# A change to a kernel

A Trainium2 kernel in raw Bass. Each change is traced through the code before it is run; then its result is given, and at the end why.

## The inputs

The reference program's inputs, by name, type and shape:

~~~text
L0_attn_h: float32 [8, 512, 256]
L0_attn_W0: float32 [256, 768]
L0_attn_W1: float32 [256, 768]
L0_ffn_centroids: float32 [8, 256]
L0_ffn_gamma: float32 [8, 256]
L0_ffn_beta: float32 [8, 256]
L0_ffn_W1: float32 [8, 1024, 256]
L0_ffn_b1: float32 [8, 1024]
L0_ffn_W2: float32 [8, 256, 1024]
L0_ffn_b2: float32 [8, 256]
L1_attn_xw: float32 [256]
L1_attn_rW: float32 [256, 256]
L1_attn_kW: float32 [256, 256]
L1_attn_vW: float32 [256, 256]
L1_attn_gW: float32 [256, 256]
L1_attn_r_la: float32 [64, 256]
L1_attn_r_lb: float32 [256, 64]
L1_attn_r_ll: float32 [256]
L1_attn_k_la: float32 [64, 256]
L1_attn_k_lb: float32 [256, 64]
L1_attn_k_ll: float32 [256]
L1_attn_v_la: float32 [64, 256]
L1_attn_v_lb: float32 [256, 64]
L1_attn_v_ll: float32 [256]
L1_attn_g_la: float32 [64, 256]
L1_attn_g_lb: float32 [256, 64]
L1_attn_g_ll: float32 [256]
L1_attn_d_la: float32 [64, 256]
L1_attn_d_lb: float32 [256, 64]
L1_attn_d_ll: float32 [256]
L1_attn_ln_w: float32 [16]
L1_attn_ln_b: float32 [16]
L1_attn_oW: float32 [256, 256]
L1_attn_init_state: float32 [16, 16, 16]
L1_attn_u: float32 [256]
L1_ffn_w_ln1: float32 [256]
L1_ffn_Wq: float32 [256, 1024]
L1_ffn_Wkva: float32 [256, 64]
L1_ffn_Wkvb: float32 [32, 512]
L1_ffn_Wo: float32 [1024, 256]
L1_ffn_w_ln2: float32 [256]
L1_ffn_Wgate: float32 [256, 8]
L1_ffn_expert_bias: float32 [8]
L1_ffn_Wg: float32 [8, 256, 128]
L1_ffn_Wu: float32 [8, 256, 128]
L1_ffn_Wd: float32 [8, 128, 256]
L1_ffn_sWg: float32 [1, 256, 128]
L1_ffn_sWu: float32 [1, 256, 128]
L1_ffn_sWd: float32 [1, 128, 256]
~~~

## The kernel

This version passes the check below. Parts that the changes do not touch are left out, as marked.

~~~python
from contextlib import ExitStack
import concourse.bass as bass
import numpy as np
from concourse import mybir
F32 = mybir.dt.float32
BF16 = mybir.dt.bfloat16
I32 = mybir.dt.int32
U32 = mybir.dt.uint32
ALU = mybir.AluOpType
ACT = mybir.ActivationFunctionType
X = mybir.AxisListType.X
P = 128
B, T, D = 8, 512, 256
NT = T // P
KD = D // P
# ... lines 16 to 18 left out
ROW = D + 1
# ... lines 20 to 25 left out
NH, ND, RD = 16, 32, 32
LORA = 64
# ... lines 28 to 30 left out
for _name, _n in (("ident", P), ("before", P), ("ones", P), ("iota", E), ("slot", SLOTS),
                  ("red", HD // 4 * 32), ("spread", P), ("mean", P), ("mask", P),
                  ("cos", T), ("sin", T)):
    if _name == "red":
        NCONST_A = _at
# ... lines 36 to 42 left out
def constants():
    c = np.zeros((P, NCONST), np.float32)
    def put(name, a):
        at, n = CONST[name]
# ... lines 47 to 67 left out
    put("mask", np.where(p[None, :] > p[:, None], -1e30, 0.0))
# ... lines 69 to 71 left out
    for base in (ND, ND + 64):
# ... lines 73 to 79 left out
    def __init__(self, tensor, at=0):
        self.tensor, self.at = tensor, at
# ... lines 82 to 108 left out
def phase_a(nc, io, dram, mem, spare, const, bank, w1s, w2s, pos_all, tile_expert, ffn_loaded):
    with ExitStack() as ctx:
        def sem(name):
            return ctx.enter_context(nc.semaphore("a_" + name))
# ... lines 113 to 136 left out
        weights_in, weights1_in = sem("weights_in"), sem("weights1_in")
# ... lines 138 to 168 left out
        h_rows = io["L0_attn_h"].rearrange("b t d -> (b t) d")
# ... lines 170 to 174 left out
        def _(sp):
            def load_x(b):
                sp.dma_start(rows_of(b), h_rows[b * T:(b + 1) * T, :].rearrange("(i p) d -> p i d", p=P)).then_inc(x_in[b], 16)
            def expert_weights(e):
                sp.dma_start(w1s[:, e * KD * F:(e + 1) * KD * F].rearrange("p (k f) -> p k f", k=KD),
                             io["W1T"][e * D:(e + 1) * D, :].rearrange("(k p) f -> p k f", p=P)).then_inc(ffn_loaded, 16)
                sp.dma_start(w2s[:, (E - 1 - e) * FC * D:(E - e) * FC * D].rearrange("p (k f) -> p k f", k=FC),
                             io["W2T"][e * F:(e + 1) * F, :].rearrange("(k p) f -> p k f", p=P)).then_inc(ffn_loaded, 16)
            load_x(0)
            sp.dma_start(const, io["const"][:, 0:NCONST_A]).then_inc(const_in, 16)
            sp.dma_start(gru_w[0], io["L0_attn_W0"].rearrange("(k p) n -> p k n", p=P)).then_inc(weights_in, 16)
            sp.dma_start(cent, io["centT"].rearrange("(k p) n -> p k n", p=P)).then_inc(weights_in, 16)
            load_x(1)
            sp.dma_start(gru_w[1], io["L0_attn_W1"].rearrange("(k p) n -> p k n", p=P)).then_inc(weights1_in, 16)
            sp.wait_ge(zeros_set, 1)
            for b in range(B - 1):
# ... lines 191 to 194 left out
                for z in range(6):
                    sp.dma_start(dram["sorted"][(6 * b + z) * P:(6 * b + z + 1) * P, :], zeros).then_inc(zeroed, 16)
# ... lines 197 to 202 left out
        def _(pe):
            ident = const[:, 0:P]
# ... lines 205 to 244 left out
            def ranks():
                pe.wait_ge(chain, 4)
                oh = onehot.rearrange("p t e -> p (t e)")
                for n, name in enumerate(("before", "ones")):
                    at = CONST[name][0]
                    last = nc.tensor.matmul(bank[6 + n][:, 0:TILES * E], const[:, at:at + P], oh, start=True, stop=True)
# ... lines 251 to 253 left out
            pe.wait_ge(weights_in, 32)
# ... lines 255 to 281 left out
        def _(act):
            def copy_in(b):
                if b >= 2:
                    act.wait_ge(kept_h, UNIT_AT[b - 2, 1] + 1)
                for k in range(KD):
                    act.wait_ge(xn_turned, KD * b + k + 1)
                    nc.scalar.activation(h0[b % 2][:, k, :], bank[6 + k][:, :], ACT.Copy).then_inc(h0_done, 1)
            def unit(b, u):
# ... lines 290 to 293 left out
                for x, (q, scale) in enumerate(((0, 1.0), (1, 1.0), (1, -1.0), (2, 1.0), (2, -1.0))):
                    nc.scalar.activation(sig[n % 2][x], bank[3 * (n % 2) + q][:, :], ACT.Sigmoid, scale=scale).then_inc(gru_sig, 1)
            def store(b):
                if b:
                    act.wait_ge(s_stored, 16 * b)
                for half in range(2):
                    act.wait_ge(s_turned, 2 * b + half + 1)
                    nc.scalar.activation(s_tok[:, 2 * half:2 * half + 2, :],
                                         bank[6 + half][:, :].rearrange("p (i d) -> p i d", i=2), ACT.Copy).then_inc(s_out, 1)
                act.wait_ge(s_out, 2 * b + 2)
                act.dma_start(dram["s"][b * T:(b + 1) * T, :].rearrange("(i p) d -> p i d", p=P), s_tok).then_inc(s_stored, 16)
# ... lines 305 to 328 left out
        def _(v):
# ... lines 330 to 383 left out
            def hottest():
# ... lines 385 to 390 left out
                iota = const[:, CONST["iota"][0]:CONST["iota"][0] + E].rearrange("p (o e) -> p o e", o=1).broadcast_to([P, TILES, E])
# ... lines 392 to 398 left out
            def positions():
# ... lines 400 to 402 left out
                one = const[:, CONST["ones"][0]:CONST["ones"][0] + TILES]
# ... lines 404 to 430 left out
                slot = const[:, CONST["slot"][0]:CONST["slot"][0] + SLOTS].rearrange("p (t o) -> p t o", o=1).broadcast_to([P, SLOTS, E])
# ... lines 432 to 462 left out
        def _(g):
# ... lines 464 to 489 left out
            for t in range(TILES):
                g.indirect_dma_start(out=dram["sorted"][:, :],
# ... lines 492 to 494 left out
def phase_b(nc, io, dram, mem, const, bank, w1s, w2s, tile_expert, ffn_loaded, loads, weights_in):
    with ExitStack() as ctx:
        def sem(name):
            return ctx.enter_context(nc.semaphore("b_" + name))
# ... lines 499 to 543 left out
        def _(sp):
            for dst, name in ((gamma, "gammaT"), (beta, "betaT"), (b1, "b1T")):
                sp.dma_start(dst, io[name][:, :]).then_inc(small_in, 16)
            def load_b2(k, u):
                e = expert_of(sp, k)
                sp.dma_start(b2[u], io["b2row"][:, bass.ds(e * D, D)].broadcast_to([P, D])).then_inc(b2_in[u], 16)
            for k in range(RING):
                sp.dma_start(xs[k], dram["sorted"][k * P:(k + 1) * P, :]).then_inc(xs_in[k], 16)
            for k in range(RING):
                load_b2(k, k)
            for dst, src in loads:
                sp.dma_start(dst, src).then_inc(weights_in, 16)
            def store(k, u):
                sp.wait_ge(g_done, k + 1 + 2)
                sp.dma_start(dram["g"][bass.ds(k * P, P), :], g_sb[u]).then_inc(g_stored[u], 16)
            with sp.Fori(0, ROUNDS) as j:
                for u in range(RING):
                    k = RING * j + u
                    store(k, u)
                    sp.dma_start(xs[u], dram["sorted"][bass.ds((k + RING) * P, P), :]).then_inc(xs_in[u], 16)
# ... lines 564 to 571 left out
        def _(pe):
            ident = const[:, 0:P]
# ... lines 574 to 612 left out
        def _(act):
# ... lines 614 to 616 left out
            def bring(k, u):
# ... lines 618 to 620 left out
                nc.scalar.activation(w1_now[u % 2][:, 0, :], w1s[:, bass.ds(e * KD * F, F)], ACT.Copy).then_inc(w1_left, 1)
# ... lines 622 to 723 left out
PAIRS = NH // 2
HGROUP = 4
GROUPS = NH // HGROUP
PSTEPS = PAIRS * NT
STEPS = NH * NT
GSTEPS = 2 * NT
CHUNKS = GROUPS * NT
# ... lines 731 to 745 left out
    steps, at = [[] for _ in range(LAG)], 0
# ... lines 747 to 756 left out
        self.at = {name: n for n, (name, _) in enumerate(table)}
# ... lines 758 to 772 left out
SECOND = 10320 + KD - HD * P // 2 + KD * 64 - NH * ND
# ... lines 774 to 790 left out
def second_weights(top, io):
    w = {"tail": top.take(NCONST - NCONST_A), "vecs": top.take(io["vecs"].shape[1]), "la_w": top.take(KD, 5 * LORA),
         "lb_w": top.take(3, D), "rkvg_w": {x: top.take(KD, D) for x in "rkvg"}, "kva_w": top.take(KD, 2 * (ND + RD)),
         "q_w": top.take(KD, NH * 64), "o_w": top.take(KD, D),
         "wo_w": top.take(NH // HGROUP, D), "gate_w": top.take(KD, ME), "gate_b": top.take(ME)}
    loads = [(w["tail"], io["const"][:, NCONST_A:NCONST]), (w["vecs"], io["vecs"][:, :]),
             (w["lb_w"], io["lbT"].rearrange("(g p) n -> p g n", p=P)),
             (w["wo_w"], io["Wo"].rearrange("(g p) n -> p g n", p=P)), (w["gate_b"], io["gate_b"][:, :].broadcast_to([P, ME]))]
    for dst, name in ([(w["la_w"], "laT"), (w["kva_w"], "kva2"), (w["q_w"], "L1_ffn_Wq"), (w["o_w"], "oWT"),
                       (w["gate_w"], "L1_ffn_Wgate")] + [(w["rkvg_w"][x], x + "WT") for x in "rkvg"]):
        loads.append((dst, io[name].rearrange("(k p) n -> p k n", p=P)))
    return w, loads
def phase_c(nc, io, dram, mem, const, psum, bank, pos_all, second, second_loads, weights_in, out):
    with ExitStack() as ctx:
        def sem(name):
            return ctx.enter_context(nc.semaphore("c_" + name))
# ... lines 807 to 809 left out
        tail, vecs, la_w, lb_w, rkvg_w, q_w, kva_w, o_w, wo_w, gate_w, gate_b = (
            second[x] for x in "tail vecs la_w lb_w rkvg_w q_w kva_w o_w wo_w gate_w gate_b".split())
# ... lines 812 to 815 left out
        spread, mean_m, mask, cos, sin = (table(x) for x in ("spread", "mean", "mask", "cos", "sin"))
        VEC = {}
        at = 0
# ... lines 819 to 825 left out
        mask_b = mem.take(P // 2).bitcast(BF16)
        ident_b = mem.take(P // 2).bitcast(BF16)
# ... lines 828 to 840 left out
        lat_tok = mem.take(NT, ND)
        turned_at = mem.at
        turned = [mem.take(NT, T) for _ in range(HGROUP)]
# ... lines 844 to 846 left out
        var_eps, rstd, ssq, rms = mem.take(NT), mem.take(NT), mem.take(NT), mem.take(NT)
        neg_half = mem.take(NT)
        idx = mem.take(NT).bitcast(U32)
        waste = mem.take(NT)
        eps_d, root = mem.take(NT), mem.take(NT)
        logits = mem.take(NT, ME)
        route = [mem.take(NT, ME) for _ in range(4)]
        routs = [mem.take(NT) for _ in range(6)]
        xb = mem.take(NT, D)
        xbT = mem.take(KD, T)
        acc = mem.take(NT, D)
        y = mem.take(KD, T)
        early = Arena(mem.tensor, turned_at)
        x_in, s_in, g_in = early.take(NT, D), early.take(NT, D), early.take(NT, D)
        xnT, dxT, lerp = early.take(KD, T), early.take(KD, T), early.take(KD, T)
        mix = {x: early.take(KD, T) for x in "vk"}
        mix["g"] = lerp
        for x, old in (("d", x_in), ("r", g_in)):
            mix[x] = old.rearrange("p i d -> p (i d)").rearrange("p (k t) -> p k t", k=KD)
        early = Arena(mem.tensor, probs_at)
        th = [early.take(T) for _ in range(3)]
        silu_g = [th[0], th[1]]
        hid = [th[2], early.take(T)]
        early = Arena(mem.tensor, prods_at)
        shuf = [early.take(T) for _ in range(2)]
        early = Arena(mem.tensor, qT_at)
        qn_w, kvb_w = early.take(GROUPS, D), early.take(GROUPS, ND)
# ... lines 874 to 880 stand in the diff
        copy_in = [sem(f"copy_in{i}") for i in range(COPIES)]
        moe_in = sem("moe_in")
        stored = sem("stored")
        made = sem("made")
        made2 = sem("made2")
        a_read, v_read = sem("a_read"), sem("v_read")
        a_read2, v_read2 = sem("a_read2"), sem("v_read2")
        x2_step = sem("x2_step")
        var_done, rstd_done = sem("var_done"), sem("rstd_done")
        xn_done, ssq_done, ms_done, rms_done, xb_done = (sem(x) for x in ("xn_done", "ssq_done", "ms_done", "rms_done", "xb_done"))
        dx_step, lerp_done = sem("dx_step"), sem("lerp_done")
        mixed = sem("mixed")
        w_step = sem("w_step")
        turned_q = sem("turned_q")
        rope_step, rope_mul, rope_dve, pool_set = sem("rope_step"), sem("rope_mul"), sem("rope_dve"), sem("pool_set")
        init_in = [sem(f"init_in{i}") for i in range(STATES)]
        v_out = sem("v_out")
        last_mm, last_read = sem("last_mm"), sem("last_read")
        ruk_done = sem("ruk_done")
        bonus_done = sem("bonus_done")
        (s_mm, s_max, s_exp, s_inv, inv_wide, s_turn, s_keep, kv_done, scan_done, prod_done, red_mm, y_read, pv_mm, inv_mm, y_raw,
         y_out) = (sem(x) for x in ("score_mm", "max", "exp", "rowinv", "inv_wide", "turn", "keep", "kv", "scan", "prod",
                                    "red", "y_read", "pv_mm", "inv_mm", "y_raw", "y_out"))
        sq_done, inv_done, ln_step, o_done = (sem(x) for x in ("sq", "inv", "ln_step", "o_done"))
        gsilu = sem("gsilu")
        ssq2_done, ms2_done, rms2_done, xc_done = (sem(x) for x in ("ssq2", "ms2", "rms2", "xc"))
        top_step, comb_in, comb_out, comb_done = sem("top_step"), sem("comb_in"), sem("comb_out"), sem("comb_done")
# ... lines 908 to 922 stand in the diff
                sp.dma_start(x_in, x_rows[bass.ds(b * T, T), :].rearrange("(i p) d -> p i d", p=P)).then_inc(x_loaded, 16)
                sp.dma_start(s_in, dram["s"][bass.ds(b * T, T), :].rearrange("(i p) d -> p i d", p=P)).then_inc(x_loaded, 16)
# ... lines 925 to 930 stand in the diff
                sp.dma_start(eu_w[e], wu.rearrange("(k p) n -> p k n", p=P)).then_inc(moe_in, 16)
                sp.dma_start(ed_w[e], wd).then_inc(moe_in, 16)
            def copy_value(b, n):
                m, at = n // HD, rho(0, n % HD)
                sp.wait_ge(kv_done, UNITS * b + n + 1)
                sp.dma_start(copies[n % COPIES],
                             dram["v"][m, at:at + HG, :].unsqueeze(0).broadcast_to([HD, HG, T])
                             ).then_inc(copy_in[n % COPIES], 16)
            def first_column(b, n):
                if n >= STATES:
                    sp.wait_ge(prod_done, UNITS * b + n - STATES + 1)
                sp.dma_start(state[n % STATES][:, 0:1], VEC["init"][:, n:n + 1]).then_inc(init_in[n % STATES], 16)
            def sequence(b, first, last):
                for m in range(KD):
                    sp.wait_ge(a_read, pre.read(b, f"pr_v{m}"))
                    sp.dma_start(dram["v"][m], proj["v"][:, m, :]).then_inc(v_out, 16)
                for n in range(STATES - 1):
                    first_column(b, n)
                sp.wait_ge(v_out, 16 * KD * b + 16 * KD)
                first_column(b, STATES - 1)
                for n in range(UNITS):
                    copy_value(b, n)
                    if n > STATES:
                        first_column(b, n - 1)
                    if n == 2 * COPIES and not first:
                        store_sequence(b - 1)
                    if n == EARLY + COPIES and not last:
# ... lines 958 to 965 left out
            sp.wait_ge(x_loaded, 32 * B)
            sp.wait_ge(stored, 16 * B + 16)
        @block.tensor
        def _(pe):
            ident = const[:, 0:P]
# ... lines 971 to 976 left out
            def product(b, name, pairs, rows=slice(0, P)):
                begin(b, name, pre, pre_read)
                dst = bank[pre.bank(name)]
                for n, (w, x) in enumerate(pairs):
                    last = nc.tensor.matmul(dst[rows, :], w, x, start=(n == 0), stop=(n == len(pairs) - 1))
                last.then_inc(made, 1)
            def turn(dst, src, name, b, table, sems, signal):
                begin(b, name, table, sems)
                for i in range(NT):
                    last = nc.tensor.transpose(dst[:, i * P:(i + 1) * P], src(i), ident)
                last.then_inc(signal, 1)
            def lora_b(b, x, name, th_tile):
                g, r0 = PAIR[x]
                for m in range(KD):
                    product(b, f"lb_{name}{m}", [(lb_w[r0:r0 + LORA, g, m * P:(m + 1) * P], th_tile[r0:r0 + LORA, :])])
            def lora_pair(b, x, z, th_tile):
                for m in range(KD):
                    for name in (f"lb_{x}{m}", f"lb_{z}{m}"):
                        begin(b, name, pre, pre_read)
                    for y in (x, z):
                        g, r0 = PAIR[y]
                        last = nc.tensor.matmul(bank[pre.bank(f"lb_{y}{m}")][:, :], lb_w[r0:r0 + LORA, g, m * P:(m + 1) * P],
                                                th_tile[r0:r0 + LORA, :], start=True, stop=True)
                    last.then_inc(made, 2)
            def project(b, x):
                src = mix[x]
                pe.wait_ge(mixed, 10 * b + 2 * MIX_ORDER.index(x) + 2)
                for m in range(KD):
# ... lines 1005 to 1022 stand in the diff
                if i < LAG:
                    pe.wait_ge(v_read, pre.read(b, ("q3", "q5")[i]))
                if qt == 0:
                    pe.wait_ge(turned_q, 9 * b + (p + 2))
                if i >= LAG:
                    pe.wait_ge(s_exp, STEPS * b + 2 * (i - LAG) + 2)
                for half in range(2):
                    rows = slice(64 * half, 64 * half + 64)
                    nc.tensor.matmul(bank[2 * (i % LAG) + half][:, 0:n], qT[rows, p, qt * P:(qt + 1) * P], ckvT[rows, 0:n],
                                     start=True, stop=False)
                for half in range(2):
                    last = nc.tensor.matmul(bank[2 * (i % LAG) + half][:, qt * P:n], ident_b, mask_b, start=False, stop=True)
                last.then_inc(s_mm, 1)
            def turn_probs(b, i):
                qt = i % NT
                if i == 0:
                    pe.wait_ge(v_read, pre.read(b, "q7"))
                for half in range(2):
                    s = 2 * i + half
                    pe.wait_ge(s_exp, STEPS * b + (s + 1))
                    if s >= 2:
                        pe.wait_ge(s_keep, STEPS * b + (s - 1))
                    for kt in range(qt + 1):
                        last = nc.tensor.transpose(bank[5 + half][:, kt * P:(kt + 1) * P], probs[s % PROBS][:, kt * P:(kt + 1) * P], ident)
                    last.then_inc(s_turn, 1)
            def reduce_state(b, g):
# ... lines 1049 to 1057 left out
            def spread_inverse(b, g):
                pe.wait_ge(inv_wide, GROUPS * b + (g + 1))
                if g < GROUPS - 1:
                    pe.wait_ge(y_raw, GROUPS * b + (g + 1))
                else:
                    pe.wait_ge(s_exp, STEPS * b + STEPS)
                for qt in range(NT):
                    last = nc.tensor.matmul(bank[7 if g < GROUPS - 1 else INV_BANK][:, qt * P:(qt + 1) * P], row_inv_wide[:, qt, :], ident,
                                            start=True, stop=True)
                last.then_inc(inv_mm, 1)
            def weigh_values(b, g, qt):
                pe.wait_ge(s_keep, STEPS * b + 2 * (GSTEPS * g + NT + qt + 1))
                if qt == 0:
                    if g:
                        pe.wait_ge(y_out, GROUPS * b + g)
                    else:
                        pe.wait_ge(a_read, pre.read(b, "lat"))
                cols = slice(qt * P, (qt + 1) * P)
                for kt in range(qt + 1):
                    for i in range(HGROUP):
# ... lines 1078 to 1100 left out
            def before_attention(b, ended):
                pe.wait_ge(lerp_done, b + 1)
                def lora_a(name, at, n):
                    product(b, "la_" + name, [(la_w[:, k, at * LORA:(at + n) * LORA], lerp[:, k, :]) for k in range(KD)],
                            rows=slice(0, n * LORA))
# ... lines 1106 to 1116 left out
                product(b, "la_dd", [(la_w[:, k, 4 * LORA:5 * LORA], mix["d"][:, k, :]) for k in range(KD)],
                        rows=slice(LORA, 2 * LORA))
# ... lines 1119 to 1134 left out
                for name in QKV:
# ... lines 1136 to 1140 left out
                    elif name == "lat":
                        pe.wait_ge(turned_q, 9 * b + 1)
                        begin(b, name, pre, pre_read)
                        for kt in range(NT):
                            last = nc.tensor.matmul(bank[pre.bank(name)][:, kt * ND:(kt + 1) * ND], ckvT[0:ND, kt * P:(kt + 1) * P],
                                                    ident[0:ND, 0:ND], start=True, stop=True)
# ... lines 1147 to 1150 left out
            full = slice(None), slice(0, T)
# ... lines 1152 to 1156 left out
            def by_tokens(b, name, tiles, lhs, rhs, n):
                result(b, name, [((slice(None), slice((i % 2) * D, (i % 2 + 1) * D)), lhs(i, c), rhs(c), c == 0, c == n - 1)
                              for i in tiles for c in range(n)], bank[post.bank(name)])
            def attention(b):
                def wo(half, odd, groups):
                    dst = bank[post.bank(f"wo{half}")]
                    i = 2 * half + odd
                    for c in groups:
                        last = nc.tensor.matmul(dst[:, odd * D:(odd + 1) * D], yT[c][:, i * P:(i + 1) * P], wo_w[:, c, :],
                                                start=(c == 0), stop=(c == GROUPS - 1))
# ... lines 1167 to 1188 left out
                pe.wait_ge(y_out, GROUPS * b + GROUPS - 1)
                wo(0, 0, range(GROUPS - 1))
                wo(1, 0, range(GROUPS - 1))
                spread_inverse(b, GROUPS - 1)
                pe.wait_ge(y_out, GROUPS * b + GROUPS)
                for half in range(2):
                    wo(half, 0, [GROUPS - 1])
                    wo(half, 1, range(GROUPS))
# ... lines 1197 to 1199 left out
            def experts(b, final):
# ... lines 1201 to 1208 left out
                pe.wait_ge(v_read2, post.read(b, "xc0"))
                pe.wait_ge(a_read2, post.read(b, "xc1"))
                result(b, "gate", [((slice(None), slice(i * ME, (i + 1) * ME)), xbT[:, k, i * P:(i + 1) * P], gate_w[:, k, :],
                                 k == 0, k == KD - 1) for i in range(NT) for k in range(KD)], bank[post.bank("gate")])
                def up(e):
                    for x, w in (("g", eg_w[e]), ("u", eu_w[e])):
                        result(b, f"{x}{e}", [(full, w[:, k, :], xbT[:, k, :], k == 0, k == KD - 1) for k in range(KD)],
                               bank[post.bank(f"{x}{e}")])
                def down(e):
                    pe.wait_ge(hid_done, post.read(b, f"u{e}"))
                    for half, name in enumerate("ab"):
                        by_tokens(b, f"d{e}{name}", (2 * half, 2 * half + 1), lambda i, c: hid[e % 2][:, i * P:(i + 1) * P],
                                  lambda c: ed_w[e], 1)
                pe.wait_ge(moe_in, 16 * 3 * (ME + 1))
                for e in range(ME + 2):
                    if e <= ME:
                        up(e)
                    elif not final:
                        pe.wait_ge(a_read2, post.read(b, last_g))
                        pe.wait_ge(hid_done, post.read(b, last_u))
                        turn_head(b + 1)
                    if e == 2:
                        reduce_state(b, EARLY // 4)
                    elif e == 6:
                        reduce_state(b, EARLY // 4 + 1)
                    elif e == ME:
                        mean_last(b)
# ... lines 1236 to 1250 stand in the diff
            attention(0)
            for b in range(B - 1):
                experts(b, False)
                before_attention(b + 1, b)
                attention(b + 1)
            experts(B - 1, True)
            gates(B - 1, 0)
            gates(B - 1, 1)
        @block.scalar
        def _(act):
            def square_head(b):
                act.wait_ge(xn_done, b + 1)
                for i in range(NT):
                    last = nc.scalar.activation(xb[:, i, :], xn[:, i, :], ACT.Square, accum_out=ssq[:, i:i + 1])
                last.then_inc(ssq_done, 1)
# ... lines 1266 to 1273 stand in the diff
            act.sem_inc(stored, 16)
            act.wait_ge(weights_in, 16 * NW)
# ... lines 1276 to 1288 stand in the diff
                return nc.scalar.activation(dst, bank[pre.bank(name)][rows, :], func, **kw)
            def take2(b, name, dst, func, **kw):
                act.wait_ge(made2, post.made(b, name))
                return nc.scalar.activation(dst, bank[post.bank(name)][:, :], func, **kw)
            def root_last(b):
                act.wait_ge(last_read, 4 * b + 1 + 2)
                nc.scalar.activation(inv[1], inv[1], ACT.Sqrt).then_inc(inv_done, 1)
            def before_attention(b, ended):
                def copy(x):
                    for m in range(KD):
                        take(b, f"pr_{x}{m}", proj[x][:, m, :], ACT.Copy).then_inc(a_read, 1)
                for n, name in enumerate(("vk", "rg")):
                    take(b, "la_" + name, th[n], ACT.Tanh).then_inc(a_read, 1)
                take(b, "la_d", th[2][0:LORA, :], ACT.Tanh).then_inc(a_read, 1)
                if ended is not None:
                    root_last(ended)
                copy("v")
                take(b, "la_dd", th[2][LORA:2 * LORA, :], ACT.Tanh).then_inc(a_read, 1)
                copy("k")
                for m in range(KD):
                    take(b, f"lb_w{m}", proj["w"][:, m, :], ACT.Exp, bias=VEC["ll_w"][:, m:m + 1]).then_inc(a_read, 1)
                    act.wait_ge(a_read, pre.read(b, f"lb_w{m}"))
                    nc.scalar.activation(proj["w"][:, m, :], proj["w"][:, m, :], ACT.Exp, scale=-1.0).then_inc(w_step, 1)
                for k in range(KD):
                    take(b, f"xb{k}", xbT[:, k, :], ACT.Copy, scale=VEC["w_ln1"][:, k:k + 1]).then_inc(a_read, 1)
                copy("r")
                if ended is not None:
# ... lines 1316 to 1318 left out
                nc.scalar.activation(x2, s_in, ACT.Copy).then_inc(x2_kept, 1)
                act.wait_ge(made, pre.made(b, "lat"))
                nc.scalar.activation(lat_tok.rearrange("p t c -> p (t c)"), bank[pre.bank("lat")][:, 0:NT * ND], ACT.Copy).then_inc(a_read, 1)
            def attention(b):
# ... lines 1323 to 1330 left out
                def keep(s):
# ... lines 1332 to 1334 left out
                    if h >= HGROUP and h % HGROUP == 0:
                        act.wait_ge(pv_mm, CHUNKS * b + (NT * (h // HGROUP - 1) + qt + 1) + CHUNKS)
                    nc.scalar.activation(turned[h % HGROUP][:, 0:qt + 1, qt * P:(qt + 1) * P],
                                         bank[5 + half][:, 0:(qt + 1) * P].rearrange("p (k c) -> p k c", c=P),
                                         ACT.Copy).then_inc(s_keep, 1)
                act.wait_ge(x2_kept, b + 1)
                for i in range(PSTEPS + LAG):
                    if i >= GSTEPS + 3 and (i - GSTEPS - 3) % GSTEPS == 0:
                        g = (i - GSTEPS - 3) // GSTEPS
                        act.wait_ge(pv_mm, CHUNKS * b + NT * (g + 1) + CHUNKS)
                        nc.scalar.activation(yT[g], bank[7][:, :], ACT.Copy).then_inc(y_raw, 1)
# ... lines 1346 to 1351 left out
                act.wait_ge(s_inv, GROUPS * b + GROUPS)
                act.wait_ge(inv_mm, GROUPS * b + GROUPS - 1)
                nc.scalar.activation(row_inv_wide.rearrange("p t (h c) -> p (t h) c", c=ND),
                                     row_inv[:, 2 * GSTEPS * (GROUPS - 1):2 * GSTEPS * GROUPS].rearrange("p (n o) -> p n o", o=1)
                                     .broadcast_to([P, 2 * GSTEPS, ND]), ACT.Copy).then_inc(inv_wide, 1)
                act.wait_ge(pv_mm, CHUNKS * b + 2 * CHUNKS)
                nc.scalar.activation(yT[GROUPS - 1], bank[7][:, :], ACT.Copy).then_inc(y_raw, 1)
                nc.scalar.activation(root, eps_d, ACT.Sqrt)
                for half in range(2):
                    act.wait_ge(v_read2, post.read(b, f"wo{half}"))
                    at = slice(2 * half, 2 * half + 2)
# ... lines 1363 to 1366 left out
                    nc.scalar.activation(root[:, at], ssq[:, at], ACT.Sqrt, scale=1.0 / D, bias=eps_d[:, 0:1]).then_inc(ms2_done, 1)
                act.wait_ge(v_read2, post.read(b, "var0"))
                nc.scalar.activation(inv[0], inv[0], ACT.Sqrt).then_inc(inv_done, 1)
                take2(b, "xc1", xbT[:, 1, :], ACT.Copy, scale=VEC["w_ln2"][:, 1:2]).then_inc(a_read2, 1)
            def experts(b, final):
# ... lines 1372 to 1374 left out
                nc.scalar.activation(routs[4], routs[4], ACT.Tanh, scale=0.5).then_inc(comb_out, 1)
                take2(b, "g0", silu_g[0], ACT.Silu).then_inc(a_read2, 1)
                take2(b, "g1", silu_g[1], ACT.Silu).then_inc(a_read2, 1)
                for e in range(2, ME + 1):
                    act.wait_ge(hid_done, post.read(b, f"u{e - 2}"))
                    take2(b, f"g{e}", silu_g[e % 2], ACT.Silu).then_inc(a_read2, 1)
                    if e == ME - 2 and not final:
                        square_head(b + 1)
                if not final:
                    right_head(b + 1)
# ... lines 1385 to 1396 left out
        def _(v):
# ... lines 1398 to 1404 left out
            def head_gate(b):
                v.wait_ge(x_loaded, 32 * b + 32)
                v.wait_ge(g_loaded, 64 * b + 64)
                nc.vector.tensor_tensor(s_in, s_in, g_in, ALU.mult).then_inc(x2_step, 1)
            def head_sum(b):
                v.wait_ge(x2_step, 4 * b + 1)
                nc.vector.tensor_tensor(s_in, x_in, s_in, ALU.add).then_inc(x2_step, 1)
            def head_stats(b):
                v.wait_ge(x2_step, 4 * b + 2)
                for i in range(NT):
                    last = nc.vector.bn_stats(stats[:, i, :], s_in[:, i, :])
                last.then_inc(x2_step, 1)
                v.wait_ge(x2_step, 4 * b + 3)
                nc.vector.memset(var_eps, EPS)
                for i in range(NT):
                    last = nc.vector.bn_aggr(mv[:, i, :], stats[:, i, :])
                last.then_inc(x2_step, 1)
                v.wait_ge(x2_step, 4 * b + 4)
                nc.vector.tensor_scalar_add(var_eps, mv[:, :, 1], EPS).then_inc(var_done, 1)
            def head_norm(b):
                v.wait_ge(rstd_done, b + 1)
                for i in range(NT):
                    last = nc.vector.tensor_scalar(xn[:, i, :], s_in[:, i, :], mv[:, i, 0:1], rstd[:, i:i + 1], ALU.subtract, ALU.mult)
                last.then_inc(xn_done, 1)
            def head_rms(b):
                v.wait_ge(ssq_done, b + 1)
                nc.vector.tensor_scalar(ssq, ssq, 1.0 / D, EPS, ALU.mult, ALU.add).then_inc(ms_done, 1)
                v.wait_ge(rms_done, b + 1)
                for i in range(NT):
                    last = nc.vector.tensor_scalar_mul(xb[:, i, :], xn[:, i, :], rms[:, i:i + 1])
                last.then_inc(xb_done, 1)
            def head_lerp(b):
                v.wait_ge(xn_turned, 2 * b + 1)
                nc.vector.tensor_copy(xnT[:, 0, :], bank[post.bank(last_g)][:, :]).then_inc(xnT_left, 1)
                v.wait_ge(xnT_left, b + 1)
                v.wait_ge(xnT_right, b + 1)
                nc.vector.tensor_scalar_mul(dxT[:, :, 0:1], xnT[:, :, 0:1], -1.0).then_inc(dx_step, 1)
                nc.vector.tensor_tensor(dxT[:, :, 1:T], xnT[:, :, 0:T - 1], xnT[:, :, 1:T], ALU.subtract).then_inc(dx_step, 1)
                v.wait_ge(dx_step, 2 * b + 2)
                for k in range(KD):
# ... lines 1445 to 1465 stand in the diff
                nc.vector.tensor_tensor(y[:, 1, :], y[:, 1, :], whole[:, :], ALU.subtract).then_inc(last_read, 1)
            def var_last(b):
                v.wait_ge(last_mm, 4 * b + 2)
                nc.vector.tensor_scalar_add(inv[1], whole[:, :], EPS).then_inc(last_read, 1)
            def ln_inv(b, m):
                v.wait_ge(inv_done, 2 * b + m + 1)
                nc.vector.reciprocal(inv[m], inv[m]).then_inc(ln_step, 1)
            def ln_scale(b, m):
                v.wait_ge(ln_step, 6 * b + 3 * m + 1)
                nc.vector.tensor_tensor(y[:, m, :], y[:, m, :], inv[m], ALU.mult).then_inc(ln_step, 1)
            def ln_affine(b, m):
                v.wait_ge(ln_step, 6 * b + 3 * m + 2)
                nc.vector.tensor_scalar(y[:, m, :], y[:, m, :], VEC["ln_w"], VEC["ln_b"], ALU.mult, ALU.add).then_inc(ln_step, 1)
            def ln_gate(b, m):
                v.wait_ge(ln_step, 6 * b + 3 * m + 3)
                v.wait_ge(gsilu, 2 * b + m + 1)
                nc.vector.tensor_tensor(y[:, m, :], y[:, m, :], proj["g"][:, m, :], ALU.mult).then_inc(o_done, 1)
            def gate_rows(b, half):
                if half == 0:
                    v.wait_ge(f_done, b + 1)
                v.wait_ge(last_mm, 4 * b + 3 + half)
                nc.vector.tensor_tensor(acc[:, 2 * half:2 * half + 2, :], acc[:, 2 * half:2 * half + 2, :],
                                        whole[:, :].rearrange("p (i d) -> p i d", i=2), ALU.mult).then_inc(last_read, 1)
            def residual(b):
                v.wait_ge(last_read, 4 * b + 1 + 4)
                v.wait_ge(x2_kept, b + 1)
                nc.vector.tensor_tensor(acc, x2, acc, ALU.add).then_inc(out_ready, 1)
# ... lines 1493 to 1498 left out
            def invert(b, g):
                v.wait_ge(s_exp, STEPS * b + 2 * GSTEPS * (g + 1))
                at = slice(2 * GSTEPS * g, 2 * GSTEPS * (g + 1))
# ... lines 1502 to 1522 left out
            def scale_values(b, g):
                v.wait_ge(inv_mm, GROUPS * b + (g + 1))
                if g < GROUPS - 1:
                    nc.vector.tensor_tensor(yT[g], yT[g], bank[7][:, :], ALU.mult).then_inc(y_out, 1)
                else:
                    v.wait_ge(y_raw, GROUPS * b + GROUPS)
                    nc.vector.tensor_tensor(yT[g], yT[g], bank[INV_BANK][:, :], ALU.mult).then_inc(y_out, 1)
            def before_attention(b, ended):
# ... lines 1531 to 1555 left out
                def rotate(n):
                    name, rows = ("ckv", P) if n == 0 else (f"q{n - 1}", P)
                    dst = ckvT if n == 0 else qT[:, n - 1, :]
                    src = bank[pre.bank(name)]
# ... lines 1560 to 1562 left out
                    nc.vector.tensor_tensor(dst[0:rows, :], src[0:rows, :], cos[0:rows, :], ALU.mult).then_inc(rope_step, 1)
                    nc.vector.stream_shuffle(shuf[n % 2][0:rows, :], src[0:rows, :], swap).then_inc(v_read, 1)
                    if n in BY_DVE:
                        v.wait_ge(v_read, pre.read(b, name))
                        nc.vector.tensor_tensor(shuf[n % 2][0:rows, :], shuf[n % 2][0:rows, :], sin[0:rows, :], ALU.mult).then_inc(rope_dve, 1)
# ... lines 1568 to 1589 left out
            def attention(b):
# ... lines 1591 to 1607 left out
                scale_values(b, GROUPS - 1)
# ... lines 1609 to 1615 left out
                for half in range(2):
                    at = slice(2 * half, 2 * half + 2)
# ... lines 1618 to 1627 left out
            def experts(b, final):
                unit(b, EARLY + 1)
                unit(b, EARLY + 2)
                iota = const[:, CONST["iota"][0]:CONST["iota"][0] + ME].rearrange("p (o e) -> p o e", o=1).broadcast_to([P, NT, ME])
# ... lines 1632 to 1669 left out
                def between(e):
# ... lines 1671 to 1684 left out
                    for at, part in ((1, head_gate), (2, head_sum), (3, head_stats), (5, head_norm), (6, head_rms), (7, head_lerp)):
# ... lines 1686 to 1688 left out
                for e in range(ME + 1):
                    if e < ME:
                        hidden(e + 1)
                    for half, name in enumerate("ab"):
# ... lines 1693 to 1697 left out
                        for i in (2 * half, 2 * half + 1):
                            src = bank[post.bank(f"d{e}{name}")][:, (i % 2) * D:(i % 2 + 1) * D]
                            weight = route[2][:, i, e:e + 1] if e < ME else 1.0
                            base = xn[:, i, :] if e == 0 else acc[:, i, :]
                            last = nc.vector.scalar_tensor_tensor(acc[:, i, :], src, weight, base, ALU.mult, ALU.add)
# ... lines 1703 to 1720 left out
        def _(g):
# ... lines 1722 to 1724 left out
            def gather(b):
# ... lines 1726 to 1728 left out
                for i in range(NT):
                    g.indirect_dma_start(out=g_in[:, i, :], out_offset=None, in_=dram["g"][:, :],
                                         in_offset=bass.IndirectOffsetOnAxis(ap=idx[:, i:i + 1], axis=0)).then_inc(g_loaded, 16)
# ... lines 1732 to 1745 left out
            def before_attention(b):
# ... lines 1747 to 1750 left out
                for n in range(1 + NH // 2):
# ... lines 1752 to 1755 left out
                    name, rows = ("ckv", P) if n == 0 else (f"q{n - 1}", P)
# ... lines 1757 to 1759 left out
                    else:
                        g.wait_ge(v_read, pre.read(b, name))
                        nc.gpsimd.tensor_tensor(shuf[n % 2][0:rows, :], shuf[n % 2][0:rows, :], sin[0:rows, :], ALU.mult).then_inc(rope_mul, 1)
                        by_pool = [k for k in range(1 + NH // 2) if k not in BY_DVE]
                        g.wait_ge(rope_mul, len(by_pool) * b + (by_pool.index(n) + 1))
                    nc.gpsimd.tensor_tensor(dst[0:rows, :], dst[0:rows, :], shuf[n % 2][0:rows, :], ALU.add).then_inc(turned_q, 1)
            def attention(b):
                def widen(gr):
                    g.wait_ge(s_inv, GROUPS * b + (gr + 1))
                    if gr:
                        g.wait_ge(inv_mm, GROUPS * b + gr)
                    one = const[:, CONST["ones"][0]:CONST["ones"][0] + ND].rearrange("p (o c) -> p o c", o=1)
                    nc.gpsimd.tensor_tensor(row_inv_wide.rearrange("p t (h c) -> p (t h) c", c=ND),
                                            row_inv[:, 2 * GSTEPS * gr:2 * GSTEPS * (gr + 1)].rearrange("p (n o) -> p n o", o=1)
                                            .broadcast_to([P, 2 * GSTEPS, ND]),
                                            one.broadcast_to([P, 2 * GSTEPS, ND]), ALU.mult).then_inc(inv_wide, 1)
# ... lines 1776 to 1798 left out
            g.wait_ge(weights_in, 16 * NW)
# ... lines 1800 to 1806 left out
            g.wait_ge(g_loaded, 64 * B)
IN_NAMES = ["L0_attn_h", "L0_attn_W0", "L0_attn_W1", "centT", "W1T", "W2T", "const",
            "gammaT", "betaT", "b1T", "b2row", "vecs", "laT", "lbT", "rWT", "kWT", "vWT", "gWT", "oWT", "Wo", "gate_b",
            "L1_ffn_Wq", "kva2", "qnT", "kvbT", "L1_ffn_Wgate", "L1_ffn_Wg", "L1_ffn_Wu", "L1_ffn_Wd",
            "L1_ffn_sWg", "L1_ffn_sWu", "L1_ffn_sWd"]
def build(nc, io, out):
    with ExitStack() as ctx:
        def scratch(name, shape):
            return nc.dram_tensor(name, shape, F32, kind="Internal").ap()
        dram = {"sorted": scratch("sorted_rows", (6 * (B - 1) * P, ROW)),
# ... lines 1817 to 1820 left out
        psum = ctx.enter_context(nc.psum_tensor("bank", [P, 8 * 512], F32))
        bank = [psum[:, i * 512:(i + 1) * 512] for i in range(8)]
        ffn_loaded = ctx.enter_context(nc.semaphore("ffn_loaded"))
        mem = Arena(arena)
        const = mem.take(NCONST_A)
# ... lines 1826 to 1833 left out
        phase_a(nc, io, dram, Arena(arena, mem.at), spare, const, bank, w1s, w2s, pos_all, tile_expert, ffn_loaded)
# ... lines 1835 to 1837 left out
        second, loads = second_weights(top, io)
        weights_in = ctx.enter_context(nc.semaphore("weights_in"))
        phase_b(nc, io, dram, free, const, bank, w1s, w2s, tile_expert, ffn_loaded, loads, weights_in)
        assert free.at <= top_at
        low = Arena(arena, after_pos)
        phase_c(nc, io, dram, low, const, psum, bank, pos_all, second, len(loads), weights_in, out)
        assert low.at <= top_at
def kernel(**inputs):
# ... lines 1846 to 1858 left out
    both = np.concatenate([order, P + order])
# ... lines 1860 to 1876 left out
    a["Wo"] = a["L1_ffn_Wo"].reshape(NH, 64, D)[:, :ND].reshape(NH * ND, D)
    a["kva2"] = np.concatenate([a["L1_ffn_Wkva"], a["L1_ffn_Wkva"]], axis=1)
    a["qnT"] = a["L1_ffn_Wq"].reshape(D, GROUPS, HGROUP, 64)[..., :ND].transpose(2, 3, 1, 0).reshape(P, GROUPS * D)
    a["kvbT"] = a["L1_ffn_Wkvb"].reshape(ND, GROUPS, HGROUP, ND).transpose(2, 3, 1, 0).reshape(P, GROUPS * ND)
    a["gate_b"] = a["L1_ffn_expert_bias"].reshape(1, ME)
    a["const"] = constants()
    nc = bacc.Bacc("TRN2", target_bir_lowering=False, num_devices=1)
    arrays, io = {}, {}
    for name in IN_NAMES:
        arrays["in_" + name] = np.ascontiguousarray(a[name])
        io[name] = nc.dram_tensor("in_" + name, arrays["in_" + name].shape, F32, kind="ExternalInput").ap()
    out = nc.dram_tensor("out_0", (B, T, D), F32, kind="ExternalOutput").ap()
    build(nc, io, out)
    r = run_bass_kernel_spmd(nc, [arrays], core_ids=[0])
    return r.results[0]["out_0"]
~~~

## The check

Each version is built for the chip and then run in the instruction-level simulator with its race detector on. The run must end, and the outputs must be finite and agree with the reference within bounds. A version can fail by a data race, a semaphore race, a deadlock, NaN or inf, wrong values, a read of memory that it has not written, or a refusal by the build. The simulator fills memory that was never written with NaN and refuses most reads of bytes that still belong to an earlier tile.

## Change 1, to the kernel above

~~~diff
--- before.py
+++ after.py
@@ -874,7 +874,8 @@
         yT = [qT[:, 2 * i, :] for i in range(NH // HGROUP)]
         sq, inv = [proj["v"][:, 0, :], kv[0]], [proj["k"][:, 0, :], kv[1]]
         ready_b = sem("ready_b")
-        fold_mm, q_folded, vo_folded = sem("fold_mm"), sem("q_folded"), sem("vo_folded")
+        vo_mm, q_mm, q_folded, vo_folded = sem("vo_mm"), sem("q_mm"), sem("q_folded"), sem("vo_folded")
+        qn_in = sem("qn_in")
         x_loaded, g_loaded, idx_set = sem("x_loaded"), sem("g_loaded"), sem("idx_set")
         xn_turned, xnT_left, xnT_right = sem("xn_turned"), sem("xnT_left"), sem("xnT_right")
         x2_kept = sem("x2_kept")
@@ -908,15 +909,15 @@
         hid_done = sem("hid")
         f_done, out_ready = sem("f_done"), sem("out_ready")
         block = ctx.enter_context(nc.Block())
-        NW = second_loads + 2
+        NW = second_loads + 1
         @block.sync
         def _(sp):
             def load(dst, src):
                 sp.dma_start(dst, src).then_inc(weights_in, 16)
+            load(kvb_w, io["kvbT"].rearrange("p (g c) -> p g c", g=GROUPS))
+            sp.dma_start(s_in, dram["s"][0:T, :].rearrange("(i p) d -> p i d", p=P)).then_inc(x_loaded, 16)
             sp.dma_start(x_in, io["L0_attn_h"][0].rearrange("(i p) d -> p i d", p=P)).then_inc(x_loaded, 16)
-            sp.dma_start(s_in, dram["s"][0:T, :].rearrange("(i p) d -> p i d", p=P)).then_inc(x_loaded, 16)
-            load(qn_w, io["qnT"].rearrange("p (g c) -> p g c", g=GROUPS))
-            load(kvb_w, io["kvbT"].rearrange("p (g c) -> p g c", g=GROUPS))
+            sp.dma_start(qn_w, io["qnT"].rearrange("p (g c) -> p g c", g=GROUPS)).then_inc(qn_in, 16)
             x_rows = io["L0_attn_h"].rearrange("b t d -> (b t) d")
             out_rows = out.rearrange("b t d -> (b t) d")
             def load_sequence(b):
@@ -925,6 +926,7 @@
             def store_sequence(b):
                 sp.wait_ge(out_ready, b + 1 + 1)
                 sp.dma_start(out_rows[bass.ds(b * T, T), :].rearrange("(i p) d -> p i d", p=P), acc).then_inc(stored, 16)
+            sp.wait_ge(g_loaded, 64)
             for e in range(ME + 1):
                 wg, wu, wd = ((io["L1_ffn_" + x][e] if e < ME else io["L1_ffn_s" + x][0]) for x in ("Wg", "Wu", "Wd"))
                 sp.dma_start(eg_w[e], wg.rearrange("(k p) n -> p k n", p=P)).then_inc(moe_in, 16)
@@ -1005,18 +1007,23 @@
                     product(b, f"pr_{x}{m}", [(rkvg_w[x][:, k, m * P:(m + 1) * P], src[:, k, :]) for k in range(KD)])
             def query(b, i):
                 product(b, f"q{i}", [(q_w[:, k, i * P:(i + 1) * P], xbT[:, k, :]) for k in range(KD)])
-            def fold(half):
-                for i in range(HGROUP):
+            def fold_values():
+                for half in range(2):
+                    for i in range(HGROUP):
+                        rows = slice(ND * i, ND * i + ND)
+                        for g in (2 * half, 2 * half + 1):
+                            last = nc.tensor.matmul(bank[2 * half][rows, (g % 2) * D:(g % 2 + 1) * D], kvb_w[rows, g, :], wo_w[rows, g, :],
+                                                    start=True, stop=True)
+                    last.then_inc(vo_mm, 1)
+            def fold_queries(pair):
+                for i in (2 * pair, 2 * pair + 1):
                     rows = slice(ND * i, ND * i + ND)
-                    if half == 0:
-                        for g in range(GROUPS):
-                            for k in range(KD):
-                                last = nc.tensor.matmul(bank[i][:, (g * KD + k) * ND:(g * KD + k + 1) * ND],
-                                                        qn_w[rows, g, k * P:(k + 1) * P], kvb_w[rows, g, :], start=True, stop=True)
-                    for g in (2 * half, 2 * half + 1):
-                        last = nc.tensor.matmul(bank[4 + i][rows, (g % 2) * D:(g % 2 + 1) * D], kvb_w[rows, g, :], wo_w[rows, g, :],
-                                                start=True, stop=True)
-                last.then_inc(fold_mm, 1)
+                    for g in range(GROUPS):
+                        for k in range(KD):
+                            at = (g * KD + k) * ND
+                            last = nc.tensor.matmul(bank[4 + i][:, at:at + ND], qn_w[rows, g, k * P:(k + 1) * P], kvb_w[rows, g, :],
+                                                    start=True, stop=True)
+                last.then_inc(q_mm, 1)
             def scores(b, i):
                 p, qt = i // NT, i % NT
                 n = (qt + 1) * P
@@ -1236,15 +1243,14 @@
                     if e:
                         down(e - 1)
                 var_last(b)
+            pe.wait_ge(weights_in, 16 * NW)
+            fold_values()
+            pe.wait_ge(qn_in, 16)
+            fold_queries(0)
             turn_head(0)
-            pe.wait_ge(weights_in, 16 * NW)
-            pe.wait_ge(xnT_left, 1)
-            pe.wait_ge(xnT_right, 1)
-            fold(0)
-            pe.wait_ge(vo_folded, HGROUP)
-            fold(1)
-            pe.wait_ge(q_folded, KD + HGROUP)
-            pe.wait_ge(vo_folded, 2 * HGROUP)
+            fold_queries(1)
+            pe.wait_ge(q_folded, KD + 2)
+            pe.wait_ge(vo_folded, 2)
             pe.wait_ge(ready_b, 2)
             pe.sem_inc(pv_mm, CHUNKS)
             before_attention(0, None)
@@ -1266,8 +1272,6 @@
             def right_head(b):
                 act.wait_ge(xn_turned, 2 * b + 2)
                 nc.scalar.activation(xnT[:, 1, :], bank[post.bank(last_u)][:, :], ACT.Copy).then_inc(xnT_right, 1)
-            square_head(0)
-            right_head(0)
             act.wait_ge(pool_set, 2)
             act.sem_inc(a_read, 1)
             act.sem_inc(a_read2, 1)
@@ -1276,13 +1280,17 @@
             q_by_head = q_w.rearrange("p k (h c) -> p k h c", c=64)
             for k in range(KD):
                 nc.scalar.activation(q_by_head[:, k, :, ND:64], q_by_head[:, k, :, ND:64], ACT.Copy, scale=0.125).then_inc(q_folded, 1)
-            act.wait_ge(fold_mm, 1)
-            for i in range(HGROUP):
-                for k in range(KD):
-                    last = nc.scalar.activation(q_by_head[:, k, i:NH:HGROUP, 0:ND],
-                                                bank[i][:, 0:GROUPS * KD * ND].rearrange("p (g k c) -> p g k c", g=GROUPS, k=KD)[:, :, k, :],
-                                                ACT.Copy, scale=0.125)
+            def fold_queries(pair):
+                act.wait_ge(q_mm, pair + 1)
+                for i in (2 * pair, 2 * pair + 1):
+                    for k in range(KD):
+                        src = bank[4 + i][:, 0:GROUPS * KD * ND].rearrange("p (g k c) -> p g k c", g=GROUPS, k=KD)
+                        last = nc.scalar.activation(q_by_head[:, k, i:NH:HGROUP, 0:ND], src[:, :, k, :], ACT.Copy, scale=0.125)
                 last.then_inc(q_folded, 1)
+            square_head(0)
+            right_head(0)
+            fold_queries(0)
+            fold_queries(1)
             def take(b, name, dst, func, **kw):
                 act.wait_ge(made, pre.made(b, name))
                 rows = slice(LORA, 2 * LORA) if name == "la_dd" else slice(0, dst.shape[0])
@@ -1445,21 +1453,19 @@
                     last = nc.vector.scalar_tensor_tensor(lerp[:, k, :], dxT[:, k, :], VEC["xw"][:, k:k + 1], xnT[:, k, :],
                                                           ALU.mult, ALU.add)
                 last.then_inc(lerp_done, 1)
+            v.wait_ge(weights_in, 16 * NW)
+            v.tensor_copy(mask_b, mask).then_inc(ready_b, 1)
+            v.tensor_copy(ident_b, const[:, 0:P]).then_inc(ready_b, 1)
             head_gate(0)
             head_sum(0)
             head_stats(0)
             head_norm(0)
+            head_lerp(0)
             head_rms(0)
-            v.wait_ge(weights_in, 16 * NW)
-            v.tensor_copy(mask_b, mask).then_inc(ready_b, 1)
-            v.tensor_copy(ident_b, const[:, 0:P]).then_inc(ready_b, 1)
-            head_lerp(0)
             for half in range(2):
-                v.wait_ge(fold_mm, half + 1)
-                for i in range(HGROUP):
-                    rows = slice(ND * i, ND * i + ND)
-                    nc.vector.tensor_copy(wo_w[rows, 2 * half:2 * half + 2, :],
-                                          bank[4 + i][rows, :].rearrange("p (g c) -> p g c", g=2)).then_inc(vo_folded, 1)
+                v.wait_ge(vo_mm, half + 1)
+                nc.vector.tensor_copy(wo_w[:, 2 * half:2 * half + 2, :],
+                                      bank[2 * half][:, :].rearrange("p (g c) -> p g c", g=2)).then_inc(vo_folded, 1)
             swap = [i ^ 1 for i in range(32)]
             def center_last(b):
                 v.wait_ge(last_mm, 4 * b + 1)
~~~

### Trace

1. The diff, hunk by hunk.
- Semaphores: `fold_mm` goes; `vo_mm`, `q_mm`, `qn_in` come.
- SP head: `NW` becomes `second_loads + 1`. The order is now `kvb_w`, `s_in`, `x_in`, `qn_w`, and `qn_w` counts on `qn_in`.
- SP: `sp.wait_ge(g_loaded, 64)` stands before the expert weight loads.
- PE: `fold` is split into `fold_values` (banks 0 and 2) and `fold_queries(pair)` (banks 4 to 7).
- PE head: folds surround `turn_head(0)`; the `xnT_left` and `xnT_right` waits go; thresholds become `KD + 2` and 2.
- ACT: `square_head(0)` and `right_head(0)` move behind `pool_set`, `weights_in` and the 0.125 scaling; the query fold becomes two calls.
- DVE: `weights_in` wait and bf16 copies move first; `head_lerp(0)` precedes `head_rms(0)`; two 128-partition copies fill `wo_w`.

2. Counts on `weights_in`. Phase b adds 16 for each of `len(loads)`, and phase c adds 16 once, for `kvb_w`. The total is 16*(second_loads+1) = 16*NW. Every wait uses the full total, so no partial sum of DMAs in flight can meet it. `qn_in` has one DMA of 16 and one wait for 16, ahead of the first read in `fold_queries(0)`.

3. Is `qn_w` protected now that DVE, ACT and Pool do not wait for it? It lies at `qT_at`. The printed later writers are the `rotate` calls, which follow `made` of a query product. PE issues those products after both query folds, and `pe.wait_ge(qn_in, 16)` precedes them. Matmuls complete in program order, so `made` covers both the DMA and PE's reads.

4. SP wait. `g_loaded` gets 4 x 16 = 64 from sequence 0. Does `gather(0)` depend on an SP load behind this wait? The loads directly behind it are the expert weights on `moe_in`, which PE awaits in `experts`; the loads of `sequence` follow those. `kvb_w`, `s_in`, `x_in` and `qn_w` are issued in front. The gather's own waits are left out, but the old head also needed `g_in` before its products, and nothing printed ties it to `moe_in`. Can gather(1) fill part of the 64? `head_gate(0)` waits for 64 before anything that frees `g_in`, so the first four must have completed.

5. `x_loaded`: both loads add 16 and the reader `head_gate(0)` waits for 32. Swapping them alters no wait.

6. `fold_values`, half 0: for i=0, rows 0:32, g=0 and 1 write bank 0 columns 0:256 and 256:512. i=1 writes partitions 32:64, up to i=3 at 96:128. Together they fill all 128 x 512 words, then `vo_mm`=1. Half 1 uses g=2,3 in bank 2, then `vo_mm`=2. DVE's `bank[2 * half][:, :]` view is [128,2,256], matching `wo_w[:, 2h:2h+2, :]`. Nothing unwritten is read.

7. In-place hazard: DVE overwrites `wo_w` groups 0,1 after `vo_mm` reaches 1, and as far as that wait alone goes PE may still read groups 2,3. These are disjoint, and the groups 0,1 reads complete before that increment.

8. Do different row tiles collide in bank 0? The old code gave each i its own bank `4 + i`; now rows 32i write the same bank, each into quadrant i. The Trainium skill's PSUM page quotes a vendor warning that row tiles may not use one bank at once, while its measured error for two row tiles is for one bank and one quadrant. Here i=0 and i=1 never share a quadrant, and no matmul accumulates. `start=True` clears bits only in the written quadrant. This is a residual risk on the vendor's stricter wording, not a demonstrated conflict.

9. `fold_queries`: pair 0 uses i=0,1 in banks 4,5, and pair 1 uses i=2,3 in banks 6,7. `at` runs 0, 32, ..., (3*2+1)*32 = 224, so columns 0:256 are written, exactly what ACT reads. Each bank has one row tile. `q_mm` is 1 then 2, and ACT waits `pair + 1`. The `[:, :, k, :]` source has [128,4,32] elements, matching heads i, i+4, i+8, i+12.

10. Can `turn_head(0)` hit a fold bank? It writes `post.bank(last_g)` and `post.bank(last_u)`. The removed `xnT` waits formerly protected them before banks 0 to 7 were written. The bank table is left out. The new folds use 0, 2, 4, 5, 6, 7, leaving 1 and 3 free, and whether the two names map there cannot be shown. If they do, `fold_queries(1)` needs no `xnT` wait.

11. Later bank reuse: PE waits `q_folded` KD+2 = 4 (two scaling increments plus two fold calls) and `vo_folded` 2 (two DVE copies). All six fold banks are therefore read before `before_attention(0)`. That function begins with `pe.wait_ge(lerp_done, b + 1)`; `head_lerp` has waited on both `xnT` semaphores by then, so the removed waits are implied.

12. Cross-engine cycle in the new head. DVE: weights, copies, gate, sum, stats, norm (needs `rstd_done`), lerp (needs PE `xn_turned` and ACT `xnT_right`), rms (needs ACT `ssq_done` and `rms_done`), then vo copies. PE: values, queries 0, `turn_head(0)` (needs normalised rows), queries 1, then waits. PE needs no `vo_folded` before turning. ACT: `pool_set`, weights, scaling, `square_head(0)` on `xn_done`, `right_head(0)` on `xn_turned` 2, folds. None waits on a later item. Among the links that are unseen is where Pool raises `pool_set`. If Pool raised it after work needing `ms_done`, ACT could not square; those lines are left out.

13. Data order on DVE: `head_lerp(0)` reads `VEC["xw"]`, loaded because `v.wait_ge(weights_in, 16 * NW)` stands first. It writes `xnT`, `dxT` and `lerp`, taken after `x_in`, `s_in` and `g_in` from the same early arena, disjoint from `xn`, `ssq` and `xb`. `head_rms` still waits `ssq_done`, so ACT's scratch writes to `xb` precede the final ones.

14. `mask_b` and `ident_b`: their sources are loaded after `weights_in`, and PE waits `ready_b` 2.

15. Weighing: no printed line fails. The riskiest accesses are the shared bank 0 writes, closed by distinct quadrants `bank[2 * half][rows, ...]`, and `fold_queries(1)` behind `turn_head(0)`, whose bank choice is unseen. The semaphore totals agree and the reuse waits cover every fold bank. The forecast is a pass, with a bank conflict the leading alternative.

Verdict before the run: it passes the check (chance of passing: 73 in 100).

### Result

The version passed the check.

## Why change 1 passed

A near version failed with a data race:

~~~text
PsumBankConflict: PSUM bank conflict (core 0): PE WRITE(bank) and the earlier PE WRITE(bank) both use PSUM bank 2, partitions 0-31, and nothing orders them: the earlier instruction is PE instruction #1424 and engine PE is only synchronized with PE instructions through #1400. PSUM collision: two Tensor Engine matmuls from different row tiles (stationary operands at SBUF partitions 0 and 32, tiling mode 32x128) write the same PSUM bank quadrant (partitions 0-127 and 0-127) without ordering. The PE array runs different row tiles of one tiling mode concurrently; on trn2 this is NRT error 1004 (PSUM_COLLISION) at 4 or more fp32 columns per matmul and silently wrong sums at 1-2 columns.
[cut]
~~~

From that version to this one (the hunks that bear on the fault; one other is left out):

~~~diff
--- before.py
+++ after.py
@@ -1013,15 +1013,14 @@
                         rows = slice(ND * i, ND * i + ND)
                         for g in (2 * half, 2 * half + 1):
-                            last = nc.tensor.matmul(bank[half][rows, (g % 2) * D:(g % 2 + 1) * D], kvb_w[rows, g, :], wo_w[rows, g, :],
+                            last = nc.tensor.matmul(bank[2 * half][rows, (g % 2) * D:(g % 2 + 1) * D], kvb_w[rows, g, :], wo_w[rows, g, :],
                                                     start=True, stop=True)
                     last.then_inc(vo_mm, 1)
             def fold_queries(pair):
-                n = GROUPS * KD * ND
                 for i in (2 * pair, 2 * pair + 1):
                     rows = slice(ND * i, ND * i + ND)
                     for g in range(GROUPS):
                         for k in range(KD):
-                            at = (i % 2) * n + (g * KD + k) * ND
-                            last = nc.tensor.matmul(bank[2 + pair][:, at:at + ND], qn_w[rows, g, k * P:(k + 1) * P], kvb_w[rows, g, :],
+                            at = (g * KD + k) * ND
+                            last = nc.tensor.matmul(bank[4 + i][:, at:at + ND], qn_w[rows, g, k * P:(k + 1) * P], kvb_w[rows, g, :],
                                                     start=True, stop=True)
                 last.then_inc(q_mm, 1)
@@ -1284,8 +1283,7 @@
             def fold_queries(pair):
                 act.wait_ge(q_mm, pair + 1)
-                n = GROUPS * KD * ND
                 for i in (2 * pair, 2 * pair + 1):
                     for k in range(KD):
-                        src = bank[2 + pair][:, (i % 2) * n:(i % 2 + 1) * n].rearrange("p (g k c) -> p g k c", g=GROUPS, k=KD)
+                        src = bank[4 + i][:, 0:GROUPS * KD * ND].rearrange("p (g k c) -> p g k c", g=GROUPS, k=KD)
                         last = nc.scalar.activation(q_by_head[:, k, i:NH:HGROUP, 0:ND], src[:, :, k, :], ACT.Copy, scale=0.125)
                 last.then_inc(q_folded, 1)
~~~

The easiest place to break is the split of `fold` over PSUM banks. In `fold_queries`, operand rows `ND * i` to `ND * i + ND` make i=0 and i=1 different row tiles, and each matmul writes all 128 partitions. `bank[4 + i]` gives each row tile its own bank, 4 to 7, and ACT reads that same bank after `q_mm`.

The near version used `bank[2 + pair]`. For pair 0, i=0 and i=1 both wrote bank 2, in disjoint columns but in the same quadrants. The message names this: row tiles at SBUF partitions 0 and 32, bank 2, partitions 0-127 and 0-127. Disjoint columns do not help, and issue order on PE does not order row tiles.

The deciding rule is in the message and on the Trainium skill's PSUM page: two row tiles of one tiling mode must not write one bank and quadrant without ordering.

`fold_values` does put four row tiles in bank 0 and four in bank 2, but `rows` also selects the output partitions, so each stays in its own quadrant, and the checker accepts that. The same page quotes a vendor guide that bars different row tiles from one bank at the same time, without a quadrant exception. That case on a chip is not run here. `q_folded` at `KD + 2` and `vo_folded` at 2 guard the later reuse.

The trace in hindsight. The forecast was right. Step 9 decided it: "Each bank has one row tile" is what the near version lacked; step 8 put the quadrant rule correctly. Step 14 is false in "their sources are loaded after `weights_in`": `ident_b` is copied from `const[:, 0:P]`, which phase a loads on `const_in`; only the mask lies in the tail that `weights_in` covers. Step 3 names only the `rotate` calls as printed later writers of the `qT_at` range; Pool's add into `dst` and the `yT` writes of ACT and DVE are printed too, and they come later, so its conclusion stands. Step 15 says "the reuse waits cover every fold bank", but step 10 had left `turn_head(0)` open, and the waits of step 11 come after it. Steps 4, 10 and 12 rested on left-out lines, among them the gather's waits, the bank table and `pool_set`. The pass settles these for the simulator: no bank conflict with `turn_head(0)` and no cycle.

To carry over. When matmuls with operands at different 32-row starts are repacked into fewer PSUM banks, compare the output quadrants of every pair of row tiles that share a bank; disjoint columns do not separate them.
